# A change to a kernel

A Trainium2 kernel in raw Bass. Each change is traced through the code before it is run; then its result is given, and at the end why.

## The inputs

From the reference program:

~~~python
kernel_name = 'mk_adj_ffn_d1_adj_r2_2a3826'
~~~

The reference program's inputs, by name, type and shape:

~~~text
x: float32 [64, 128, 128]
adj: int32 [64, 128, 128]
L0_gnn_W_msg: float32 [128, 128]
L0_gnn_W_upd: float32 [128, 128]
L0_gnn_bias: float32 [128]
L0_ffn_Wr: float32 [128, 8]
L0_ffn_br: float32 [8]
L0_ffn_ln_g: float32 [8, 128]
L0_ffn_ln_b: float32 [8, 128]
L0_ffn_W1: float32 [8, 128, 512]
L0_ffn_b1: float32 [8, 512]
L0_ffn_W2: float32 [8, 512, 128]
L0_ffn_b2: float32 [8, 128]
~~~

## The kernel

This version passes the check below. Parts that the changes do not touch are left out, as marked.

~~~python
import numpy as np
import concourse.bass as bass
from concourse import mybir
from contextlib import ExitStack
F32, F16, BF16, I32 = mybir.dt.float32, mybir.dt.float16, mybir.dt.bfloat16, mybir.dt.int32
ALU = mybir.AluOpType
ACT = mybir.ActivationFunctionType
AX = mybir.AxisListType
P = 128
B, N, D = 64, 128, 128
E, H = 8, 512
C = H // P
TOKENS = B * N
EPS = 1e-5
G = 8
HG = G // 2
STEPS = B // G
PAIRS = [(a, b) for a in range(E) for b in range(a + 1, E)]
NP = len(PAIRS)
SEG = TOKENS + P
PAD_SEG = NP * SEG
TILES = TOKENS // P + NP - 1
MU, RS, WA, WB, TOK, ROW = D, D + 1, D + 2, D + 3, D + 4, D + 8
BIG = -3.0e38
class Done:
    def __init__(self, engine, sem):
        self.engine, self.sem, self.base, self.n = engine, sem, 0, 0
    def __call__(self, instruction):
        instruction.then_inc(self.sem, 1)
        self.n += 1
        return self.base + self.n
    def wait(self, mark):
        self.engine.wait_ge(self.sem, mark)
    def rebase(self, base):
        self.base, self.n = base, 0
def moe_gnn(nc, x, adj, W_msg, W_upd, bias, Wr, br, ln_g, ln_b, W1, b1, W2, b2, out):
    ctx = ExitStack()
    with ctx:
        def sb(name, shape, dt):
            return ctx.enter_context(nc.sbuf_tensor(name, shape, dt))
        def sem(name):
            return ctx.enter_context(nc.semaphore(name))
        rows = nc.dram_tensor("rows", (PAD_SEG + P, ROW), F32, kind="Internal").ap()
# ... lines 44 to 84 left out
        X = sb("X", [P, 2, G, D], F32)
        ADJ = sb("ADJ", [P, 2, G, N], I32)
        AF = sb("AF", [P, G, N], F32)
        XN = sb("XN", [P, G, D], F32)
        XNT = sb("XNT", [P, 2, HG * P], F32)
        AGT = sb("AGT", [P, 2, HG * P], F32)
        U = sb("U", [P, 2, HG, D], F32)
        T = sb("T", [P, 2, HG, D], F32)
        SR = sb("SR", [P, 2, G, ROW], F32)
        XT = sb("XT", [P, G, D], F32)
        XTT = sb("XTT", [P, 2, HG * P], F32)
# ... lines 96 to 104 left out
        L = sb("L", [P, 4, G, E], F32)
# ... lines 106 to 115 left out
        fld = sb("fld", [P, 4], F32)
        experts = sb("experts", [1, P, 4], I32)
        tile_row = sb("tile_row", [1, P], I32)
        fill = sb("fill", [1, NP], I32)
        RA = sb("RA", [P, 4, ROW], F32)
        RC = sb("RC", [P, 4, ROW], F32)
# ... lines 122 to 127 left out
        o = sb("o", [P, 4, D], F32)
        o1 = sb("o1", [P, 2, D], F32)
        bank = [ctx.enter_context(nc.psum_tensor(f"bank{i}", [P, 512], F32)) for i in range(8)]
        consts = sem("consts")
# ... lines 132 to 135 left out
        dve = sem("dve_done")
# ... lines 137 to 140 left out
        ve2_ready, r2_ready = sem("ve2_ready"), sem("r2_ready")
        xn_ready, xt_ready = sem("xn_ready"), sem("xt_ready")
        ta_done, s2_done, xt_done, lg_done = sem("ta_done"), sem("s2_done"), sem("xtr_done"), sem("lg_done")
        adj_f32 = sem("adj_f32")
        xnt_ready, u_ready, xtt_ready = sem("xnt_ready"), sem("u_ready"), sem("xtt_ready")
        deg_used, msg_used, x2_ready = sem("deg_used"), sem("msg_used"), sem("x2_ready")
        lg_used, gap_ready, ex_ready = sem("lg_used"), sem("gap_ready"), sem("ex_ready")
        oh_ready, rank_done, pos_ready = sem("oh_ready"), sem("rank_done"), sem("pos_ready")
        rows_free = sem("rows_free")
        scattered = [sem(f"scattered{i}") for i in range(2)]
        total_done, fld_ready, fld_row = sem("total_done"), sem("fld_ready"), sem("fld_row")
        tab_ready, fill_ready, padded = sem("tab_ready"), sem("fill_ready"), sem("padded")
        weights_ready = sem("weights_ready")
        ra_in = [sem(f"ra_in{i}") for i in range(4)]
        rc_in = [sem(f"rc_in{i}") for i in range(4)]
        xs_ready, xtb_done, xh_ready, xl_ready = sem("xs_ready"), sem("xtb_done"), sem("xh_ready"), sem("xl_ready")
        z_done, g_ready, h_ready, y_done = sem("z_done"), sem("g_ready"), sem("h_ready"), sem("y_done")
        o_ready = sem("o_ready")
        passed = sem("passed")
        stored = [sem(f"stored{i}") for i in range(4)]
        block = ctx.enter_context(nc.Block())
        N_GNN_W = 5 + HG
        N_FFN_W = 6
        def wait_alone(eng, semaphore, value):
            eng.wait_ge(semaphore, value)
            eng.sem_inc(passed, 1)
        def live(j, lag, n):
            return not isinstance(j, int) or 0 <= j - lag < n
        def late(j, k):
            return not isinstance(j, int) or j - k >= 0
        def stage_a(step):
            for j in range(STEPS + 2):
                step(j, j // 2, j % 2)
        B_FIRST = 8
        B_TURNS = (TILES - 3 - B_FIRST) // 4
        B_LAST = B_FIRST + 4 * B_TURNS
        def near(t, th, q, k):
            return t + k, th + (q + k) // 4, (q + k) % 4
        def stage_b(eng, step, last, rebase=None):
            for t in range(B_FIRST):
                step(t, t // 4, t % 4)
            with eng.Fori(B_FIRST // 4, B_LAST // 4) as i:
                if rebase:
                    rebase(i)
                for k in range(4):
                    step(4 * i + k, i, k)
            if rebase:
                rebase(B_LAST // 4)
            for t in range(B_LAST, last):
                step(t, t // 4, t % 4)
        def load_experts(eng, t, n):
            return nc.values_load_multi_w_load_instructions(
                experts[0:1, bass.ds(t, 1), 0:n].rearrange("o t f -> o (t f)"), engines=[eng.engine], min_val=0,
                max_val=E - 1, skip_runtime_bounds_check_because="an expert's index times 0 or 1")[1]
        @block.sync
        def _(sp):
            def load(j, jh, par):
                if not live(j, 0, STEPS):
                    return
                if late(j, 2):
                    wait_alone(sp, x2_ready, 2 * (j - 1))
                    wait_alone(sp, adj_f32, j - 1)
                sp.dma_start(X[:, par], x[bass.ds(j * G, G)].rearrange("g n f -> n g f"))\
                    .then_inc(x_in[par], 16)
                sp.dma_start(ADJ[:, par], adj[bass.ds(j * G, G)].rearrange("g n f -> n g f"))\
                    .then_inc(adj_in[par], 16)
            for j in range(STEPS):
                load(j, j // 2, j % 2)
            sp.wait_ge(consts, N_CONSTS)
            sp.dma_start(rows[PAD_SEG:PAD_SEG + P, :], padrow[:, :]).then_inc(padded, 16)
            sp.wait_ge(fill_ready, 1)
            with sp.Fori(0, NP) as i:
                at = sp.value_load(fill[0:1, bass.ds(i, 1)], min_val=0, max_val=PAD_SEG - P)
                sp.dma_start(rows[bass.ds(at, P), :], padrow[:, :]).then_inc(padded, 16)
            for par in range(2):
                sp.wait_ge(scattered[par], 16 * G * STEPS // 2)
            sp.wait_ge(padded, 16 * (NP + 1))
            sp.wait_ge(tab_ready, 6)
            def load_rows(t, th, q):
                if live(t, 0, TILES):
                    at = sp.value_load(tile_row[0:1, bass.ds(t, 1)], min_val=0, max_val=PAD_SEG)
                    if late(t, 4):
                        wait_alone(sp, o_ready, t - 3)
                        wait_alone(sp, stored[q], 16 * th)
                    sp.dma_start(RC[:, q], rows[bass.ds(at, P), :]).then_inc(rc_in[q], 16)
                t3, _, q3 = near(t, th, q, 3)
                if live(t, -3, TILES):
                    load_ra(t3, q3)
            def load_ra(t, q):
                at = sp.value_load(tile_row[0:1, bass.ds(t, 1)], min_val=0, max_val=PAD_SEG)
                if late(t, 4):
                    wait_alone(sp, xs_ready, t - 3)
                sp.dma_start(RA[:, q], rows[bass.ds(at, P), :]).then_inc(ra_in[q], 16)
            for t in range(3):
                load_ra(t, t)
            stage_b(sp, load_rows, TILES)
            for q in range(4):
                sp.wait_ge(stored[q], 16 * len(range(q, TILES, 4)))
        @block.gpsimd
        def _(pool):
            n = [0]
            def const(instruction):
                instruction.then_inc(consts, 1)
                n[0] += 1
            def settle():
                pool.wait_ge(consts, n[0])
            const(pool.memset(ident[:], 0.0))
            const(pool.memset(ones_f[:], 1.0))
            const(pool.memset(ones_row[:], 1.0))
            const(pool.memset(tri[:], 1.0))
            const(pool.memset(ones_b[:], 1.0))
            const(pool.memset(nhalf[:], -0.5))
            const(pool.memset(padrow[:], 0.0))
            const(pool.memset(pre[:], 0.0))
# ... lines 255 to 309 left out
            stage_a(step)
            def store(t, th, q):
                if live(t, 0, TILES):
                    wait_alone(pool, o_ready, t + 1)
                    pool.indirect_dma_start(
                        out[:, :], bass.IndirectOffsetOnAxis(ap=RC[:, q, TOK:TOK + 1].bitcast(I32), axis=0),
                        o[:, q, :], None, bounds_check=TOKENS - 1, oob_is_err=False).then_inc(stored[q], 16)
            stage_b(pool, store, TILES)
        @block.scalar
        def _(act):
            act.dma_start(wmsg[:], W_msg).then_inc(gnn_w, 16)
            act.dma_start(wupd[:], W_upd).then_inc(gnn_w, 16)
            act.dma_start(wr[:], Wr).then_inc(gnn_w, 16)
            act.dma_start(brb[:], br.rearrange("(o e) -> o e", o=1).partition_broadcast(P)).then_inc(gnn_w, 16)
            act.dma_start(b2row[:], b2.rearrange("(o e) d -> o e d", o=1).partition_broadcast(2)).then_inc(gnn_w, 16)
            for g in range(HG):
                act.dma_start(bias_row[:, g, :], bias.rearrange("(o d) -> o d", o=1)).then_inc(gnn_w, 16)
            act.dma_start(small_rows[0:E, :], ln_g).then_inc(ffn_w, 16)
            act.dma_start(small_rows[E:2 * E, :], ln_b).then_inc(ffn_w, 16)
            act.dma_start(small_rows[2 * E:, :], b1.rearrange("e (c p) -> (e c) p", p=P)).then_inc(ffn_w, 16)
            act.dma_start(w1f[:], W1.rearrange("e d h -> d e h")).then_inc(ffn_w, 16)
            for e in range(2):
                act.dma_start(w2f[:, e * 4:(e + 1) * 4], W2[e * 4:(e + 1) * 4].rearrange("e (c p) d -> p e c d", p=P))\
                    .then_inc(ffn_w, 16)
            def step(j, jh, par):
                if live(j, 2, STEPS):
                    act.wait_ge(gap_ready, j - 1)
                    nc.scalar.activation(rt[:, 7], rt[:, 6], ACT.Exp).then_inc(ex_ready, 1)
                if live(j, 0, STEPS):
                    act.wait_ge(adj_in[par], 16 * (jh + 1))
                    if late(j, 1):
                        act.wait_ge(ta_done, 2 * j)
                    nc.scalar.activation(AF[:], ADJ[:, par], ACT.Copy).then_inc(adj_f32, 1)
                    for h in range(2):
                        act.wait_ge(ta_done, 2 * j + h + 1)
                        if late(j, 1):
                            act.wait_ge(s2_done, 2 * (j - 1) + h + 1)
                        nc.scalar.activation(XNT[:, h], bank[0][:], ACT.Copy).then_inc(xnt_ready, 1)
                        nc.scalar.activation(AGT[:, h], bank[1][:], ACT.Copy).then_inc(xnt_ready, 1)
                    for h in range(2):
                        act.wait_ge(s2_done, 2 * j + h + 1)
                        if late(j, 1):
                            act.wait_ge(msg_used, HG * (2 * (j - 1) + h + 1))
                        nc.scalar.activation(U[:, h].rearrange("p g d -> p (g d)"), bank[2][:], ACT.Copy)\
                            .then_inc(u_ready, 1)
                if live(j, 1, STEPS):
                    for h in range(2):
                        act.wait_ge(xt_done, 2 * (j - 1) + h + 1)
                        if late(j, 2):
                            act.wait_ge(lg_done, 2 * (j - 2) + h + 1)
                        nc.scalar.activation(XTT[:, h], bank[0][:], ACT.Copy).then_inc(xtt_ready, 1)
            stage_a(step)
            def tile(t, th, q):
                def high(t, q):
                    act.wait_ge(xtb_done, t + 1)
                    nc.scalar.activation(xh[:, q], bank[6 + q % 2][:, 0:P], ACT.Copy).then_inc(xh_ready, 1)
                def gelu(t, q, k, ex):
                    u = 2 * t + k
                    z = 2 * (q % 2) + k
                    wait_alone(act, z_done, u + 1)
                    for c in range(C):
                        nc.scalar.activation(gl[:, z, c * P:(c + 1) * P], bank[z][:, c * P:(c + 1) * P], ACT.Gelu,
                                             bias=b1c[c][:, bass.ds(ex, 1)], scale=sc[:, 2:3])\
                            .then_inc(g_ready, 1)
                if isinstance(t, int) and t == 0:
                    act.wait_ge(weights_ready, 1)
                    act.wait_ge(tab_ready, 6)
                    high(0, 0)
                    high(1, 1)
                if live(t, 0, TILES):
                    ex = load_experts(act, t, 2)
                    for c in range(C):
                        for k in range(2):
                            act.lower_ap(b1c[c][:, bass.ds(ex[k], 1)])
                    gelu(t, q, 0, ex[0])
                if live(t, -2, TILES):
                    high(t + 2, (q + 2) % 4)
                if live(t, 0, TILES):
                    gelu(t, q, 1, ex[1])
            stage_b(act, tile, TILES)
        @block.tensor
        def _(pe):
            mm = nc.tensor.matmul
            pe.wait_ge(consts, N_CONSTS)
            pe.wait_ge(ffn_w, 16 * N_FFN_W)
            ns = 2 * E + E * C
            nc.tensor.transpose(bank[7][:, 0:ns], small_rows[:, :], ident[0:ns, 0:ns]).then_inc(setup_pe, 1)
            pe.wait_ge(dve, 1)
            for e in range(E):
                for c in range(C):
                    mm(bank[6][:, c * E + e:c * E + e + 1], w1f[:, e, c * P:(c + 1) * P], small_cols[:, E + e:E + e + 1],
                       start=True, stop=True).then_inc(setup_pe, 1)
            pe.wait_ge(gnn_w, 16 * N_GNN_W)
            def step(j, jh, par):
                if live(j, 2, STEPS):
                    pe.wait_ge(oh_ready, j - 1)
                    if late(j, 3):
                        pe.wait_ge(pos_ready, j - 2)
                    mm(bank[7][:, 0:G * NP], tri[:], oh[:].rearrange("p g n -> p (g n)"), start=True, stop=False)
                    mm(bank[7][:, 0:G * NP], ones_b[:], pre[:, 0:G].rearrange("p g n -> p (g n)"), start=False,
                       stop=True).then_inc(rank_done, 1)
                if live(j, 0, STEPS):
                    for h in range(2):
                        pe.wait_ge(xn_ready, G * j + HG * (h + 1))
                        if h == 0:
                            pe.wait_ge(adj_f32, j + 1)
                            if late(j, 1):
                                pe.wait_ge(deg_used, j)
                            if late(j, 2):
                                pe.wait_ge(xtt_ready, 2 * (j - 1))
                        if h == 1 or late(j, 1):
                            pe.wait_ge(xnt_ready, 2 * (2 * j + h))
                        for g in range(HG):
# ... lines 423 to 435 left out
                            mm(bank[2][:, g * P:(g + 1) * P], XNT[:, h, g * P:(g + 1) * P], wupd[:], start=False,
                               stop=(g == HG - 1))
                        for g in range(HG):
                            last = mm(bank[3 + h][:, g * P:(g + 1) * P], AGT[:, h, g * P:(g + 1) * P], wmsg[:],
                                      start=True, stop=True)
                        last.then_inc(s2_done, 1)
                if live(j, 1, STEPS):
                    for h in range(2):
                        pe.wait_ge(xt_ready, (G + 1) * (j - 1) + HG * (h + 1))
                        if h == 0:
                            if live(j, 0, STEPS):
                                pe.wait_ge(xnt_ready, 2 * (2 * j + 2))
                            elif late(j, 2):
                                pe.wait_ge(xtt_ready, 2 * (j - 1))
                        else:
                            pe.wait_ge(xtt_ready, 2 * (j - 1) + 1)
                        for g in range(HG):
                            last = nc.tensor.transpose(bank[0][:, g * P:(g + 1) * P], XT[:, h * HG + g, :], ident[:])
                        last.then_inc(xt_done, 1)
                    for h in range(2):
                        pe.wait_ge(xtt_ready, 2 * (j - 1) + h + 1)
                        if late(j, 2):
                            pe.wait_ge(lg_used, j - 1)
                        for g in range(HG):
                            gg = h * HG + g
                            last = mm(bank[6][:, gg * E:(gg + 1) * E], XTT[:, h, g * P:(g + 1) * P], wr[:],
                                      start=True, stop=True)
                        last.then_inc(lg_done, 1)
            stage_a(step)
            pe.wait_ge(pos_ready, STEPS)
            mm(bank[7][:, 0:NP], ones_b[:], pre[:, 0], start=True, stop=True).then_inc(total_done, 1)
            pe.wait_ge(fld_ready, 1)
            for f in range(3):
                mm(bank[5][0:1, f * P:(f + 1) * P], fld[:, f:f + 1], ident[:], start=True, stop=True)\
                    .then_inc(fld_row, 1)
            pe.wait_ge(weights_ready, 1)
            pe.wait_ge(tab_ready, 6)
            def turn(t, q):
                pe.wait_ge(xs_ready, t + 1)
                nc.tensor.transpose(bank[6 + q % 2][:, 0:P], xs[:, q % 2, :], ident[:]).then_inc(xtb_done, 1)
            def up(t, q, k, ex):
                z = 2 * (q % 2) + k
                if k == 0:
                    pe.wait_ge(xl_ready, t + 1)
                for c in range(C):
                    zz = bank[z][:, c * P:(c + 1) * P]
                    wh = w1h[c][:, bass.ds(ex, 1), :]
                    mm(zz, wh, xh[:, q], start=True, stop=False)
                    mm(zz, wh, xl[:, q], start=False, stop=False)
                    last = mm(zz, w1l[c][:, bass.ds(ex, 1), :], xh[:, q], start=False, stop=True)
                last.then_inc(z_done, 1)
            def down(t, q, k, ex):
                u, z = 2 * t + k, 2 * (q % 2) + k
                pe.wait_ge(h_ready, 2 * (u + 1))
                y = bank[4 + q % 2][:, k * D:(k + 1) * D]
                mm(y, ones2[:], b2t[:, bass.ds(ex, 1), :], start=True, stop=False)
                for c in range(C):
                    mm(y, hh[:, z, c * P:(c + 1) * P], w2h[c][:, bass.ds(ex, 1), :], start=False, stop=False)
                    mm(y, hh[:, z, c * P:(c + 1) * P], w2l[c][:, bass.ds(ex, 1), :], start=False, stop=False)
                    last = mm(y, hl[:, z, c * P:(c + 1) * P], w2h[c][:, bass.ds(ex, 1), :], start=False,
                              stop=(c == C - 1))
                last.then_inc(y_done, 1)
            def addresses_up(ex):
                for c in range(C):
                    for w in (w1h, w1l):
                        pe.lower_ap(w[c][:, bass.ds(ex, 1), :], for_matmul_weights=True)
            def addresses_down(ex):
                pe.lower_ap(b2t[:, bass.ds(ex, 1), :])
                for c in range(C):
                    for w in (w2h, w2l):
                        pe.lower_ap(w[c][:, bass.ds(ex, 1), :])
            def tile(t, th, q):
                if isinstance(t, int) and t == 0:
                    turn(0, 0)
                    turn(1, 1)
                ex = load_experts(pe, t, 4)
                if live(t, 0, TILES):
                    addresses_up(ex[0])
                    up(t, q, 0, ex[0])
                if live(t, -2, TILES):
                    turn(t + 2, (q + 2) % 4)
                if live(t, 1, TILES):
                    addresses_down(ex[2])
                    down(t - 1, (q + 3) % 4, 0, ex[2])
                if live(t, 0, TILES):
                    addresses_up(ex[1])
                    up(t, q, 1, ex[1])
                if live(t, 1, TILES):
                    addresses_down(ex[3])
                    down(t - 1, (q + 3) % 4, 1, ex[3])
            stage_b(pe, tile, TILES + 1)
        @block.vector
        def _(v):
            ts, tt, stt = nc.vector.tensor_scalar, nc.vector.tensor_tensor, nc.vector.scalar_tensor_tensor
            done = Done(v, dve)
            v.wait_ge(consts, N_CONSTS)
            v.wait_ge(setup_pe, 1)
            cols = done(nc.vector.tensor_copy(small_cols[:], bank[7][:, 0:2 * E + E * C]))
            v.wait_ge(ffn_w, 16 * N_FFN_W)
            v.wait_ge(gnn_w, 16 * N_GNN_W)
            m = done(nc.vector.tensor_reduce(amw[:], w1f[:], AX.X, ALU.max, apply_absolute_value=True))
            done(nc.vector.tensor_reduce(amax[:, 1:2], w2f[:].rearrange("p e c d -> p (e c d)"), AX.X, ALU.max,
                                         apply_absolute_value=True))
            done(nc.vector.tensor_reduce(amax[0:2, 3:4], b2row[:].rearrange("p e d -> p (e d)"), AX.X, ALU.max,
                                         apply_absolute_value=True))
            v.wait_ge(setup_pe, 1 + E * C)
            m = done(tt(b1s[:], bank[6][:, 0:E * C].rearrange("p (c e) -> p c e", c=C),
                        small_cols[:, 2 * E:].rearrange("p (e c) -> p c e", c=C), ALU.add))
            done.wait(m)
            for c in range(C):
                done(nc.vector.tensor_copy(b1c[c][:], b1s[:, c]))
            done(nc.vector.tensor_reduce(amax[:, 2:3], b1s[:].rearrange("p c e -> p (c e)"), AX.X, ALU.max, apply_absolute_value=True))
            m = done(tt(amw[:], amw[:], small_cols[:, 0:E], ALU.mult))
            done.wait(m)
            nc.vector.tensor_reduce(amax[:, 0:1], amw[:], AX.X, ALU.max, apply_absolute_value=True)\
                .then_inc(amax_in, 1)
            v.wait_ge(amax_out, 1)
            m = done(ts(sc[:, 0:1], amax_all[:, 0:1], 1e-30, None, ALU.max))
            m = done(tt(sc[:, 1:2], amax_all[:, 1:2], amax_all[:, 3:4], ALU.max))
            done.wait(m)
            done(ts(sc[:, 1:2], sc[:, 1:2], 1e-30, None, ALU.max))
            m = done(stt(sc[:, 7:8], sc[:, 0:1], float(D), amax_all[:, 2:3], ALU.mult, ALU.add))
            done.wait(m)
            m = done(ts(sc[:, 8:9], sc[:, 7:8], 1.0, None, ALU.max))
            done.wait(m)
            done(ts(sc[:, 9:10].bitcast(I32), sc[:, 0:1].bitcast(I32), 0x7F800000, None, ALU.bitwise_and))
            done(ts(sc[:, 10:11].bitcast(I32), sc[:, 1:2].bitcast(I32), 0x7F800000, None, ALU.bitwise_and))
# ... lines 563 to 574 left out
            done(ts(b2sc[:], b2row[:], sc[0:2, 4:5], None, ALU.mult))
            m = done(ts(ones2[0:2, :], ident[0:2, :], 0.0, sc[0:2, 5:6], ALU.mult, ALU.add))
            done.wait(m)
            for e in range(E):
# ... lines 579 to 585 left out
            for c in range(C):
                done(tt(w1l[c][:], w1f[:, :, c * P:(c + 1) * P], w1h[c][:], ALU.subtract))
                done(stt(w2l[c][:], w2f[:, :, c], sc[:, 4:5], w2h[c][:], ALU.mult, ALU.subtract))
            m = done(tt(b2hi32[:], b2sc[:], b2hi[:], ALU.subtract))
            done.wait(m)
            m = done(tt(b2hi32[:], b2hi32[:], b2hi[:], ALU.subtract))
            done.wait(m)
            stt(b2t[0:2].rearrange("p e d -> p (e d)"), b2hi32[:].rearrange("p e d -> p (e d)"), halfsel[:, 0:1],
                b2hi[:].rearrange("p e d -> p (e d)"), ALU.mult, ALU.add).then_inc(weights_ready, 1)
            l, q1, o1_, q2 = (L[:, i] for i in range(4))
            m1, k1, m2, k2, hi, key, gap, ex, den, w1_, w2_, sw, dw, sdw, lo = (rt[:, i] for i in range(15))
            shape = [P, G, E]
            def wide(a):
                return a.unsqueeze(2).to_broadcast(shape)
            def step(j, jh, par):
                if live(j, 2, STEPS):
                    v.wait_ge(lg_done, 2 * (j - 1))
                    tt(l, bank[6][:, 0:G * E].rearrange("p (g e) -> p g e", g=G),
                       brb[:].unsqueeze(1).to_broadcast(shape), ALU.add).then_inc(lg_used, 1)
                    v.wait_ge(lg_used, j - 1)
                    m = done(nc.vector.tensor_reduce(m1, l, AX.X, ALU.max))
# ... lines 607 to 614 left out
                    done.wait(m)
                    m = done(stt(q2, o1_, BIG, l, ALU.mult, ALU.add))
                    done.wait(m)
                    m = done(nc.vector.tensor_reduce(m2, q2, AX.X, ALU.max))
                    done.wait(m)
                    tt(gap, m2, m1, ALU.subtract).then_inc(gap_ready, 1)
                    m = done(tt(q1, q2, wide(m2), ALU.is_equal))
                    done.wait(m)
                    m = done(tt(q1, q1, rev[:], ALU.mult))
# ... lines 624 to 629 left out
                    done.wait(m)
                    m = done(stt(key, hi, float(E), lo, ALU.mult, ALU.add))
                    done.wait(m)
                    m = done(tt(oh[:], keys[:], key.unsqueeze(2).to_broadcast([P, G, NP]), ALU.is_equal))
                    done.wait(m)
                    for g in range(G):
                        i_ = tt(pre[:, g + 1], pre[:, g], oh[:, g], ALU.add)
                        if g < G - 1:
                            m = done(i_)
                            done.wait(m)
                        else:
                            i_.then_inc(oh_ready, 1)
                if live(j, 0, STEPS):
# ... lines 643 to 649 left out
                    if late(j, 1):
                        v.wait_ge(r1_ready, j)
                    ts(ve1[:], mv1[:, :, 1], EPS, None, ALU.add).then_inc(ve1_ready, 1)
                if live(j, 1, STEPS):
                    p1 = 1 - par
# ... lines 655 to 658 left out
                    done.wait(m)
                    stt(dg[:, 2], bank[5][:, 0:G], 0.0, dg[:, 1], ALU.is_gt, ALU.mult).then_inc(deg_used, 1)
                    v.wait_ge(deg_used, j)
                    for h in range(2):
                        v.wait_ge(s2_done, 2 * (j - 1) + h + 1)
                        v.wait_ge(u_ready, 2 * (j - 1) + h + 1)
                        for g in range(HG):
                            gg = h * HG + g
                            stt(T[:, h, g], bank[3 + h][:, g * P:(g + 1) * P], dg[:, 2, gg:gg + 1], U[:, h, g],
                                ALU.mult, ALU.add).then_inc(msg_used, 1)
                    for h in range(2):
                        v.wait_ge(msg_used, HG * (2 * (j - 1) + h + 1))
                        if late(j, 2):
                            v.wait_ge(rows_free, j - 1)
                        stt(SR[:, p1, h * HG:(h + 1) * HG, 0:D], T[:, h], 0.0, X[:, p1, h * HG:(h + 1) * HG],
                            ALU.max, ALU.add).then_inc(x2_ready, 1)
                    v.wait_ge(x2_ready, 2 * j)
                    for g in range(G):
# ... lines 677 to 681 left out
                    if late(j, 2):
                        v.wait_ge(r2_ready, j - 1)
                    m = done(ts(ve2[:, 0], mv2[:, :, 1], EPS, None, ALU.add))
                    done.wait(m)
                    stt(ve2[:, 1], ve2[:, 0], EPS, mv2[:, :, 1], ALU.mult, ALU.add).then_inc(ve2_ready, 1)
                    done(nc.vector.tensor_copy(SR[:, p1, :, MU], mv2[:, :, 0]))
                if live(j, 0, STEPS):
# ... lines 689 to 703 left out
                if live(j, 2, STEPS):
                    v.wait_ge(ex_ready, j - 1)
                    m = done(ts(den, ex, 1.0, None, ALU.add))
                    done.wait(m)
                    m = done(nc.vector.reciprocal(w1_, den))
# ... lines 709 to 716 left out
                    done.wait(m)
                    done(tt(SR[:, par, :, WA], w1_, sdw, ALU.add))
                    done(tt(SR[:, par, :, WB], w2_, sdw, ALU.subtract))
                    done(nc.vector.tensor_copy(SR[:, par, :, TOK].bitcast(I32), tok[:]))
                    v.wait_ge(rank_done, j - 1)
                    m = done(nc.vector.tensor_copy(pre[:, 0], pre[:, G]))
                    m = done(tt(rk[:], bank[7][:, 0:G * NP].rearrange("p (g n) -> p g n", g=G), rowb[:], ALU.add))
                    done.wait(m)
                    m = done(tt(rk[:], rk[:], oh[:], ALU.mult))
                    m = done(ts(tok[:], tok[:], float(G * N), None, ALU.add))
                    done.wait(m)
                    with nc.allow_low_precision(reason="sums of whole numbers below 2**24"):
                        nc.vector.tensor_reduce(pos[:, par], rk[:], AX.X, ALU.add).then_inc(pos_ready, 1)
            stage_a(step)
            v.wait_ge(pos_ready, STEPS)
            done(nc.vector.memset(fld[:, 3:4], 0.0))
            v.wait_ge(total_done, 1)
            done(nc.vector.tensor_copy(cntf[:], bank[7][:, 0:NP]))
            m = done(ts(cnti[:], bank[7][:, 0:NP], float(P - 1), None, ALU.add))
            done.wait(m)
            tt(fill[:], cntf[0:1], rowb[0:1, 0], ALU.add).then_inc(fill_ready, 1)
            m = done(ts(cnti[:], cnti[:], 7, None, ALU.logical_shift_right))
            done.wait(m)
            m = done(nc.vector.tensor_copy(ntf[:], cnti[:]))
            done.wait(m)
            m = done(nc.vector.tensor_copy(inc[:, 0], ntf[:]))
            done.wait(m)
            a, s = 0, 1
            while s < NP:
                done(tt(inc[:, 1 - a, s:], inc[:, a, s:], inc[:, a, :NP - s], ALU.add))
                m = done(nc.vector.tensor_copy(inc[:, 1 - a, :s], inc[:, a, :s]))
                done.wait(m)
                a, s = 1 - a, 2 * s
            last = inc[:, a]
            m = done(tt(tw[:, 0], last, ntf[:], ALU.subtract))
            done.wait(m)
            done(ts(tw[:, 1], tw[:, 0], tcol[:, 0:1], None, ALU.is_le))
            m = done(ts(tw[:, 2], last, tcol[:, 0:1], None, ALU.is_gt))
            done.wait(m)
            m = done(tt(tw[:, 1], tw[:, 1], tw[:, 2], ALU.mult))
            m = done(ts(tw[:, 3], tw[:, 0], tcol[:, 0:1], -float(P), ALU.subtract, ALU.mult))
            done.wait(m)
            m = done(tt(tw[:, 3], tw[:, 3], rowb[:, 0], ALU.add))
            done.wait(m)
            m = done(ts(tw[:, 3], tw[:, 3], float(PAD_SEG), None, ALU.subtract))
            done.wait(m)
            m = done(tt(tw[:, 3], tw[:, 3], tw[:, 1], ALU.mult))
            done(tt(tw[:, 0], exp_a[:], tw[:, 1], ALU.mult))
            m = done(tt(tw[:, 2], exp_b[:], tw[:, 1], ALU.mult))
            done.wait(m)
            done(nc.vector.tensor_reduce(fld[:, 0:1], tw[:, 0], AX.X, ALU.add))
            done(nc.vector.tensor_reduce(fld[:, 1:2], tw[:, 2], AX.X, ALU.add))
            m = done(nc.vector.tensor_reduce(fld[:, 2:3], tw[:, 3], AX.X, ALU.add))
            done.wait(m)
            ts(fld[:, 2:3], fld[:, 2:3], float(PAD_SEG), None, ALU.add).then_inc(fld_ready, 1)
            v.wait_ge(fld_row, 3)
            for k in range(2):
                nc.vector.tensor_copy(experts[:, :, k], bank[5][0:1, k * P:(k + 1) * P]).then_inc(tab_ready, 1)
                nc.vector.tensor_copy(experts[:, 1:, 2 + k], bank[5][0:1, k * P:(k + 1) * P - 1])\
                    .then_inc(tab_ready, 1)
            nc.vector.memset(experts[:, 0, 2:4], 0).then_inc(tab_ready, 1)
            nc.vector.tensor_copy(tile_row[:], bank[5][0:1, 2 * P:3 * P]).then_inc(tab_ready, 1)
            def normal(t, th, q):
                v.wait_ge(ra_in[q], 16 * (th + 1))
                ts(xs[:, q % 2], RA[:, q, 0:D], RA[:, q, MU:MU + 1], RA[:, q, RS:RS + 1], ALU.subtract, ALU.mult)\
                    .then_inc(xs_ready, 1)
            def low(t, q):
                v.wait_ge(xh_ready, t + 1)
                tt(xl[:, q], bank[6 + q % 2][:, 0:P], xh[:, q], ALU.subtract).then_inc(xl_ready, 1)
            def high_half(t, q, k):
                u, z = 2 * t + k, 2 * (q % 2) + k
                v.wait_ge(g_ready, C * (u + 1))
                ts(hh[:, z], gl[:, z], sc[:, 5:6], None, ALU.mult).then_inc(h_ready, 1)
            def low_half(t, q, k):
                u, z = 2 * t + k, 2 * (q % 2) + k
                v.wait_ge(h_ready, 2 * u + 1)
                stt(hl[:, z], gl[:, z], sc[:, 5:6], hh[:, z], ALU.mult, ALU.subtract).then_inc(h_ready, 1)
            def combine_a(t, th, q):
                v.wait_ge(y_done, 2 * (t + 1))
                v.wait_ge(rc_in[q], 16 * (th + 1))
                done(stt(o1[:, q % 2], bank[4 + q % 2][:, 0:D], RC[:, q, WA:WA + 1], RC[:, q, 0:D], ALU.mult,
                         ALU.add))
            def combine_b(t, th, q, a_done):
                done.wait(a_done)
                stt(o[:, q], bank[4 + q % 2][:, D:2 * D], RC[:, q, WB:WB + 1], o1[:, q % 2], ALU.mult, ALU.add)\
                    .then_inc(o_ready, 1)
            def tile(t, th, q):
                _, th2, q2 = near(t, th, q, -2)
                if isinstance(t, int) and t == 0:
                    normal(0, 0, 0)
                    normal(1, 0, 1)
                    low(0, 0)
                    low(1, 1)
                    normal(2, 0, 2)
                if live(t, 2, TILES):
                    combine_a(t - 2, th2, q2)
                    a_done = done.base + done.n
                if live(t, 0, TILES):
                    high_half(t, q, 0)
                if live(t, 2, TILES):
                    combine_b(t - 2, th2, q2, a_done)
                if live(t, 0, TILES):
                    low_half(t, q, 0)
                if live(t, -2, TILES):
                    low(t + 2, q2)
                if live(t, 0, TILES):
                    high_half(t, q, 1)
                if live(t, -3, TILES):
                    normal(*near(t, th, q, 3))
                if live(t, 0, TILES):
                    low_half(t, q, 1)
            b0 = [done.base + done.n, 0]
            def rebase_b(i):
                done.rebase(b0[0] + 4 * i - 2)
            stage_b(v, tile, TILES + 2, rebase_b)
N_CONSTS = 12 + 3 + 3 * (E - 1) + 5
RMAX = bass.bass_isa.ReduceOp.max
_INS = ["x", "adj", "L0_gnn_W_msg", "L0_gnn_W_upd", "L0_gnn_bias", "L0_ffn_Wr", "L0_ffn_br", "L0_ffn_ln_g",
        "L0_ffn_ln_b", "L0_ffn_W1", "L0_ffn_b1", "L0_ffn_W2", "L0_ffn_b2"]
def kernel(**inputs):
    import numpy as _np
    import concourse.bacc as _bacc
    from concourse.bass_utils import run_bass_kernel_spmd as _run
    nc = _bacc.Bacc("TRN2", target_bir_lowering=False, num_devices=1)
    arrays, args = {}, []
    for name in _INS:
        a = _np.ascontiguousarray(inputs[name])
        arrays[f"in_{name}"] = a
        args.append(nc.dram_tensor(f"in_{name}", a.shape, mybir.dt.from_np(a.dtype), kind="ExternalInput").ap())
    out = nc.dram_tensor("out_rows", (TOKENS, D), F32, kind="ExternalOutput").ap()
    moe_gnn(nc, *args, out)
    r = _run(nc, [arrays], core_ids=[0])
    return r.results[0]["out_rows"].reshape(B, N, D)
~~~

## The check

Each version is built for the chip and then run in the instruction-level simulator with its race detector on. The run must end, and the outputs must be finite and agree with the reference within bounds. A version can fail by a data race, a semaphore race, a deadlock, NaN or inf, wrong values, a read of memory that it has not written, or a refusal by the build. The simulator fills memory that was never written with NaN and refuses most reads of bytes that still belong to an earlier tile.

## Change 1, to the kernel above

~~~diff
--- before.py
+++ after.py
@@ -215,7 +215,7 @@
             for par in range(2):
                 sp.wait_ge(scattered[par], 16 * G * STEPS // 2)
             sp.wait_ge(padded, 16 * (NP + 1))
-            sp.wait_ge(tab_ready, 6)
+            sp.wait_ge(tab_ready, 7)
             def load_rows(t, th, q):
                 if live(t, 0, TILES):
                     at = sp.value_load(tile_row[0:1, bass.ds(t, 1)], min_val=0, max_val=PAD_SEG)
@@ -373,17 +373,16 @@
                             .then_inc(g_ready, 1)
                 if isinstance(t, int) and t == 0:
                     act.wait_ge(weights_ready, 1)
-                    act.wait_ge(tab_ready, 6)
+                    act.wait_ge(tab_ready, 7)
                     high(0, 0)
-                    high(1, 1)
+                if live(t, -1, TILES):
+                    high(t + 1, (q + 1) % 4)
                 if live(t, 0, TILES):
                     ex = load_experts(act, t, 2)
                     for c in range(C):
                         for k in range(2):
                             act.lower_ap(b1c[c][:, bass.ds(ex[k], 1)])
                     gelu(t, q, 0, ex[0])
-                if live(t, -2, TILES):
-                    high(t + 2, (q + 2) % 4)
                 if live(t, 0, TILES):
                     gelu(t, q, 1, ex[1])
             stage_b(act, tile, TILES)
@@ -469,7 +468,7 @@
                 mm(bank[5][0:1, f * P:(f + 1) * P], fld[:, f:f + 1], ident[:], start=True, stop=True)\
                     .then_inc(fld_row, 1)
             pe.wait_ge(weights_ready, 1)
-            pe.wait_ge(tab_ready, 6)
+            pe.wait_ge(tab_ready, 7)
             def turn(t, q):
                 pe.wait_ge(xs_ready, t + 1)
                 nc.tensor.transpose(bank[6 + q % 2][:, 0:P], xs[:, q % 2, :], ident[:]).then_inc(xtb_done, 1)
@@ -512,18 +511,18 @@
                 if live(t, 0, TILES):
                     addresses_up(ex[0])
                     up(t, q, 0, ex[0])
-                if live(t, -2, TILES):
-                    turn(t + 2, (q + 2) % 4)
-                if live(t, 1, TILES):
+                if live(t, 2, TILES):
                     addresses_down(ex[2])
-                    down(t - 1, (q + 3) % 4, 0, ex[2])
+                    down(t - 2, (q + 2) % 4, 1, ex[2])
                 if live(t, 0, TILES):
                     addresses_up(ex[1])
                     up(t, q, 1, ex[1])
                 if live(t, 1, TILES):
                     addresses_down(ex[3])
-                    down(t - 1, (q + 3) % 4, 1, ex[3])
-            stage_b(pe, tile, TILES + 1)
+                    down(t - 1, (q + 3) % 4, 0, ex[3])
+                if live(t, -2, TILES):
+                    turn(t + 2, (q + 2) % 4)
+            stage_b(pe, tile, TILES + 2)
         @block.vector
         def _(v):
             ts, tt, stt = nc.vector.tensor_scalar, nc.vector.tensor_tensor, nc.vector.scalar_tensor_tensor
@@ -772,9 +771,11 @@
             v.wait_ge(fld_row, 3)
             for k in range(2):
                 nc.vector.tensor_copy(experts[:, :, k], bank[5][0:1, k * P:(k + 1) * P]).then_inc(tab_ready, 1)
-                nc.vector.tensor_copy(experts[:, 1:, 2 + k], bank[5][0:1, k * P:(k + 1) * P - 1])\
+                back = 1 if k == 0 else 2
+                nc.vector.tensor_copy(experts[:, back:, 3 - k], bank[5][0:1, k * P:(k + 1) * P - back])\
                     .then_inc(tab_ready, 1)
-            nc.vector.memset(experts[:, 0, 2:4], 0).then_inc(tab_ready, 1)
+            nc.vector.memset(experts[:, 0, 3:4], 0).then_inc(tab_ready, 1)
+            nc.vector.memset(experts[:, 0:2, 2:3], 0).then_inc(tab_ready, 1)
             nc.vector.tensor_copy(tile_row[:], bank[5][0:1, 2 * P:3 * P]).then_inc(tab_ready, 1)
             def normal(t, th, q):
                 v.wait_ge(ra_in[q], 16 * (th + 1))
@@ -806,24 +807,21 @@
                     normal(0, 0, 0)
                     normal(1, 0, 1)
                     low(0, 0)
-                    low(1, 1)
                     normal(2, 0, 2)
+                if live(t, -1, TILES):
+                    low(t + 1, (q + 1) % 4)
+                if live(t, 0, TILES):
+                    high_half(t, q, 0)
                 if live(t, 2, TILES):
                     combine_a(t - 2, th2, q2)
                     a_done = done.base + done.n
-                if live(t, 0, TILES):
-                    high_half(t, q, 0)
+                if live(t, -3, TILES):
+                    normal(*near(t, th, q, 3))
                 if live(t, 2, TILES):
                     combine_b(t - 2, th2, q2, a_done)
                 if live(t, 0, TILES):
                     low_half(t, q, 0)
-                if live(t, -2, TILES):
-                    low(t + 2, q2)
-                if live(t, 0, TILES):
                     high_half(t, q, 1)
-                if live(t, -3, TILES):
-                    normal(*near(t, th, q, 3))
-                if live(t, 0, TILES):
                     low_half(t, q, 1)
             b0 = [done.base + done.n, 0]
             def rebase_b(i):
~~~

### Trace

**Step 1. The hunks.**
- sync: `tab_ready` wait 6→7, before `tile_row` reads.
- scalar: same wait 6→7. `high(1, 1)` and the mid-tile `high(t + 2)` go, and `high(t + 1, (q + 1) % 4)` opens each tile (`xh`, banks 6/7, `xtb_done`, `xh_ready`).
- tensor: 6→7. Tile order is now up(t,0), down(t-2,1), up(t,1), down(t-1,0), turn(t+2), run to `TILES + 2` (banks 0-7, `h_ready`, `y_done`).
- vector tables: `experts` column 3 holds the first expert shifted by 1, column 2 the second shifted by 2, with two memsets.
- vector tile: low(t+1), high_half(t,0), combine_a(t-2), normal(t+3), combine_b(t-2), low_half(t,0), high_half(t,1), low_half(t,1).

**Step 2. The table and its count.** Does 7 match? Increments: k=0 two, k=1 two, memsets two, `tile_row` one, which is 7, all from Vector. At k=0, `experts[:, 1:, 3]` takes 127 elements from `[0:127]`. At k=1, `experts[:, 2:, 2]` takes 126 from `[128:254]`. The memsets fill index 0 of column 3 and indices 0-1 of column 2, so every entry is written once. int32 SBUF writes from a PSUM read are legal on Vector. PE pairs `ex[2]` with down(t-2, k=1), the second expert of t-2, and `ex[3]` with down(t-1, k=0), the first expert of t-1. These agree.

**Step 3. Trip bounds.** TILES = 64+28-1 = 91, B_TURNS = 80//4 = 20, B_LAST = 88. The Fori covers t = 8..87, where t+3 ≤ 90 and t-2 ≥ 6. The PE tail runs 88..92: t=91 does down(89,1) and down(90,0), and t=92 does down(90,1). Index 92 is inside 128. Turn covers 0, 1, then 2..90; high and low cover 0, then 1..90. Nothing is skipped or doubled.

**Step 4. Y banks 4/5.** `y_done` order is now (0,0), (0,1), (1,0), (1,1)..., so `2 * (t' + 1)` still means both halves of t'. For combine_a(8), at t=10, the wait is 18, reached by down(8,1) at PE tile 10. Does down(t-1,0) overwrite tile t-3's bank too early? It waits `h_ready` ≥ 4t-2, from low_half(t-1,0), which follows combine_b(t-3) in Vector tile t-1. At t=10: 38, and combine_b(7) precedes it. down(t-2,1) uses the same bank as its own completed k=0 half. Its start flag clears bits, not data, as the Trainium skill's PSUM page states, and no group is open there. The Vector reader of that bank waits for this very group, so there is no collision either.

**Step 5. Z banks 0-3, the riskiest part.** Before, down(t-2,1) ran in PE tile t-1, so both z banks were free before up(t,0). Now it runs later. up(t,0) reuses bank 2*(t%2), last read by gelu(t-2,0). PE tile t-1 has already run down(t-2,0), whose wait is `h_ready` ≥ 4(t-2)+2: low_half(t-2,0) finished, hence gelu(t-2,0) finished. up(t,1) reuses the odd bank, and down(t-2,1), just before it, waits for 4(t-2)+4. At t=10: 34 and 36. Both close by the new order itself.

**Step 6. `gl`, `hh`, `hl`.** gelu(t,k) waits `z_done` 2t+k+1, so it follows up(t,k) and the Vector reads just named. high_half(t,k) writes `hh[:, z]`, last read by down(t-2,k). It waits `g_ready` C*(2t+k+1), gelu waited for up(t,k), and up(t,k) comes after down(t-2,k). The Trainium skill's TensorE page says matmuls complete in program order, so those reads are over. `h_ready` still counts 4t+1..4t+4 in order high 0, low 0, high 1, low 1, matching `2 * u + 1`.

**Step 7. Banks 6/7, `xs`, `xh`, `xl`.** turn(t+2) writes bank 6+t%2, read by high(t) and low(t). It waits `xs_ready` t+3, from normal(t+2) in Vector tile t-1, which begins with low(t), and low(t) waited for high(t). The first trips: normal(2) is issued before low(1), but turn(2) needs only bank 6, and low(0) precedes normal(2). turn(3) needs normal(3), in tile 0 after low(1). Closed.
- `xs`: normal(t+3) reuses the slot of turn(t+1). low(t+1) earlier in the same tile waited `xh_ready` t+2, hence `xtb_done` t+2. normal(2) has low(0) before it.
- `xh`, `xl`: slot (t+1)%4 was last used by up(t-3). high(t+1) and low(t+1) depend on turn(t+1), issued after up(t-1,1). low(t-3)'s read is covered too, since turn(t+1) waits on a later Vector instruction.

**Step 8. `o1`, `o`, RA, RC, marks.** combine_a(t-2) overwrites the `o1` slot read by combine_b(t-4). Its `y_done` wait leads through down(t-2,1) to low_half(t-2,1), after combine_b(t-4). The read of `o1` by combine_b waits on `a_done`, and normal between them does not touch `dve`. Rebase: before t=8 six combine_a calls ran, and 4*2-2 = 6. RA reload for t+3 waits `xs_ready` t, which is normal(t-1), the slot's last reader. RC for t waits `o_ready` t-3 and `stored[q]`, which also protects `o`.

**Step 9. Can the engines form a cycle?** Vector tile t starts with low(t+1): high(t+1) opens ACT tile t and needs turn(t+1), the end of PE tile t-1. That PE tile needs low_half(t-2,0), normal(t+1) and low(t-1), all from Vector tile t-2 or before. high_half(t,0) needs up(t,0), which needs low(t) from tile t-1. combine_a(t-2) needs down(t-2,1), which needs only up(t,0) and `h_ready` from tile t-2. high_half(t,1) needs up(t,1), directly behind. normal(t+3) needs SP tile t, which waits for combine_b(t-4) and its store, and for normal(t-1). Trip 0: turns 0 and 1, normals 0-2 and the three early RA loads stand ahead of low(1). Tail: combine_a(90) at t=92 waits 182, reached by down(90,1). No cycle appears.

**Step 10. Semaphore and build matters.** Each touched semaphore keeps one incrementing engine, except the DMA ones, which keep one slot each. Address lowering still comes just before its use, nine for down and eight for up, so register demand is not visibly greater. Pool's partly left out: step does not appear in these hunks, and its use of `tab_ready`, if any, is not printed.

**Step 11. Weighing.** No fault was found. The riskiest new access is up(t,0) into bank 2*(t%2) while down(t-2,1) is still pending, closed by `pe.wait_ge(h_ready, 2 * (u + 1))` in down(t-2,0) at the previous tile. The forecast is a pass, with the residue in unprinted lines and register allocation.

Verdict before the run: it passes the check (chance of passing: 93 in 100).

### Result

The version passed the check.

## Why change 1 passed

A near version failed with a data race:

~~~text
PsumBankConflict: PSUM bank conflict (core 0): PE WRITE(bank4) and the earlier DVE READ(bank4) both use PSUM bank 4, partitions 0-31, and nothing orders them: the earlier instruction is DVE instruction #957 and engine PE is only synchronized with DVE instructions through #956.
[cut]
~~~

From that version to this one:

~~~diff
--- before.py
+++ after.py
@@ -175,6 +175,4 @@
         B_TURNS = (TILES - 3 - B_FIRST) // 4
         B_LAST = B_FIRST + 4 * B_TURNS
-        def y_slot(q):
-            return bank[4 + q % 2][:, q // 2 * 2 * D:(q // 2 + 1) * 2 * D]
         def near(t, th, q, k):
             return t + k, th + (q + k) // 4, (q + k) % 4
@@ -489,5 +487,5 @@
                 u, z = 2 * t + k, 2 * (q % 2) + k
                 pe.wait_ge(h_ready, 2 * (u + 1))
-                y = y_slot(q)[:, k * D:(k + 1) * D]
+                y = bank[4 + q % 2][:, k * D:(k + 1) * D]
                 mm(y, ones2[:], b2t[:, bass.ds(ex, 1), :], start=True, stop=False)
                 for c in range(C):
@@ -798,9 +796,9 @@
                 v.wait_ge(y_done, 2 * (t + 1))
                 v.wait_ge(rc_in[q], 16 * (th + 1))
-                done(stt(o1[:, q % 2], y_slot(q)[:, 0:D], RC[:, q, WA:WA + 1], RC[:, q, 0:D], ALU.mult,
+                done(stt(o1[:, q % 2], bank[4 + q % 2][:, 0:D], RC[:, q, WA:WA + 1], RC[:, q, 0:D], ALU.mult,
                          ALU.add))
             def combine_b(t, th, q, a_done):
                 done.wait(a_done)
-                stt(o[:, q], y_slot(q)[:, D:2 * D], RC[:, q, WB:WB + 1], o1[:, q % 2], ALU.mult, ALU.add)\
+                stt(o[:, q], bank[4 + q % 2][:, D:2 * D], RC[:, q, WB:WB + 1], o1[:, q % 2], ALU.mult, ALU.add)\
                     .then_inc(o_ready, 1)
             def tile(t, th, q):
@@ -815,16 +813,14 @@
                 if live(t, 0, TILES):
                     high_half(t, q, 0)
-                if live(t, -3, TILES):
-                    normal(*near(t, th, q, 3))
-                if live(t, 0, TILES):
-                    low_half(t, q, 0)
                 if live(t, 2, TILES):
                     combine_a(t - 2, th2, q2)
                     a_done = done.base + done.n
-                if live(t, 0, TILES):
-                    high_half(t, q, 1)
+                if live(t, -3, TILES):
+                    normal(*near(t, th, q, 3))
                 if live(t, 2, TILES):
                     combine_b(t - 2, th2, q2, a_done)
                 if live(t, 0, TILES):
+                    low_half(t, q, 0)
+                    high_half(t, q, 1)
                     low_half(t, q, 1)
             b0 = [done.base + done.n, 0]
~~~

The tightest place is the reuse of the two Y banks. `down(t,0)` writes `bank[4 + q % 2]`, the bank that `combine_a(t-2)` and `combine_b(t-2)` read. Its only guard is `pe.wait_ge(h_ready, 2 * (u + 1))`, that is 4t+2, met by `low_half(t, q, 0)`. That wait covers the reads only if Vector issues them before that instruction. In the passing version `combine_b(t - 2, th2, q2, a_done)` stands ahead of `low_half(t, q, 0)`, so it does.

The near version put `low_half(t, q, 0)` before `combine_a` and `combine_b`. The message fits: PE is synchronized through DVE #956, likely a `low_half(t,0)`, while the unordered bank 4 read, #957, is likely the `combine_a(t-2)` right after it. The message does not name the source lines. `y_slot` gave tiles t and t-2 different columns, so the values did not overlap, but the bank stayed `4 + q % 2`.

The deciding rule, in the message and on the Trainium skill's PSUM page, goes by bank and partitions, not by bytes: on the chip, a TensorE write and a VectorE read in one bank and quadrant at the same time collide even at disjoint columns. The chip case is not run.

The trace in hindsight. Step 4 decided it: at t=10, `down(9,0)` waits for 38, set by `low_half(9,0)`, which follows `combine_b(7)`, and tiles 7 and 9 share bank 5. The recount gives the same values. Step 11 called the Z banks riskiest, while the near run points to the Y banks; step 4 had already closed those. 

The pass settles, for the simulator, the unprinted Pool lines and the register demand that steps 10 and 11 left open. It does not settle the chip.

To carry over. When Vector instructions are reordered around one that signals TensorE, check that every read of a PSUM bank which TensorE then rewrites still stands before that signal; separate columns of the same bank do not remove the conflict.
